# Pacing the x-tile loads on the sync queue with a sliding window over earlier loads

A Trainium2 kernel in raw Bass, reviewed for correctness before it was run.

## The reference

~~~python
import numpy as np
import jax
import jax.numpy as jnp
def _softmax(x, axis=-1):
    return jax.nn.softmax(x, axis=axis)
def _gelu(x):
    return jax.nn.gelu(x, approximate=True)
def _silu(x):
    return jax.nn.silu(x)
def _sigmoid(x):
    return jax.nn.sigmoid(x)
def _layernorm(x, axis=-1, eps=1e-05):
    m = jnp.mean(x, axis=axis, keepdims=True)
    v = jnp.var(x, axis=axis, keepdims=True)
    return (x - m) / jnp.sqrt(v + eps)
def _scatter_add(tgt, idx, src, axis=0):
    return tgt.at[idx].add(src)
def _segment_sum(src, seg, n):
    return jax.ops.segment_sum(src, seg, n)
kernel_name = 'mk_conv_seq_d2_conv_nchw16_r2_356d16'
def setup_inputs(seed: int=0):
    np.random.seed(seed)
    _w = jnp.asarray
    def _rec_inputs():
        import jax
        import jax.numpy as jnp
        _gk = jax.random.key(seed)
        x = -7.109e-05 + 0.9999 * jax.random.normal(jax.random.fold_in(_gk, 1), (1, 16, 1024, 1024), jnp.float32)
        return x
    x = _rec_inputs()
    def _L0_conv_setup():
        import jax, jax.numpy as jnp
        import numpy as np
        EPS = 1e-06
        key = jax.random.key(seed)
        k0, k1, k2 = jax.random.split(key, 3)
        B, H, S, MW = (1, 16, 1024, 32)
        x = jax.random.normal(k0, (B, H, S, S), dtype=jnp.float32)
        W1 = jax.random.normal(k1, (1, MW), dtype=jnp.float32)
        b1 = jnp.zeros((MW,), dtype=jnp.float32)
        W2 = jax.random.normal(k2, (MW, H), dtype=jnp.float32) * (1.0 / np.sqrt(MW))
        b2 = jnp.zeros((H,), dtype=jnp.float32)
        c = jnp.float32(0.1)
        L_multiplier = jnp.float32(1.0)
        init_L = jnp.float32(512.0)
        return {'x': x, 'W1': W1, 'b1': b1, 'W2': W2, 'b2': b2, 'c': c, 'L_multiplier': L_multiplier, 'init_L': init_L}
    _L0_conv_all = _L0_conv_setup()
    _L0_conv_in = {k: v for k, v in _L0_conv_all.items() if k in ('W1', 'b1', 'W2', 'b2', 'c', 'L_multiplier', 'init_L')}
    del _L0_conv_all
    def _L1_conv_setup():
        import jax, jax.numpy as jnp
        import numpy as np
        B, N, T, S = (1, 16, 1024, 1024)
        G, I = (1, 2)
        M = N // G
        key = jax.random.key(seed)
        ks = jax.random.split(key, 8)
        return {'inputs': jax.random.normal(ks[0], (B, N, T, S), dtype=jnp.float32), 'qw1': jax.random.normal(ks[1], (B, T, G, I, M), dtype=jnp.float32) * 0.05, 'qw2': jax.random.normal(ks[2], (B, T, G, I, M), dtype=jnp.float32) * 0.05, 'kw1': jax.random.normal(ks[3], (B, S, G, I, M), dtype=jnp.float32) * 0.05, 'kw2': jax.random.normal(ks[4], (B, S, G, I, M), dtype=jnp.float32) * 0.05, 'qdd': jax.random.normal(ks[5], (B, T, G, M), dtype=jnp.float32) * 0.05, 'kdd': jax.random.normal(ks[6], (B, S, G, M), dtype=jnp.float32) * 0.05, 'w': jax.random.normal(ks[7], (G, M, M), dtype=jnp.float32) * 0.02}
    _L1_conv_all = _L1_conv_setup()
    _L1_conv_in = {k: v for k, v in _L1_conv_all.items() if k in ('qw1', 'qw2', 'kw1', 'kw2', 'qdd', 'kdd', 'w')}
    del _L1_conv_all
    return {'x': x, 'L0_conv_W1': _L0_conv_in['W1'], 'L0_conv_b1': _L0_conv_in['b1'], 'L0_conv_W2': _L0_conv_in['W2'], 'L0_conv_b2': _L0_conv_in['b2'], 'L0_conv_c': _L0_conv_in['c'], 'L0_conv_L_multiplier': _L0_conv_in['L_multiplier'], 'L0_conv_init_L': _L0_conv_in['init_L'], 'L1_conv_qw1': _L1_conv_in['qw1'], 'L1_conv_qw2': _L1_conv_in['qw2'], 'L1_conv_kw1': _L1_conv_in['kw1'], 'L1_conv_kw2': _L1_conv_in['kw2'], 'L1_conv_qdd': _L1_conv_in['qdd'], 'L1_conv_kdd': _L1_conv_in['kdd'], 'L1_conv_w': _L1_conv_in['w']}
def reference(x, L0_conv_W1, L0_conv_b1, L0_conv_W2, L0_conv_b2, L0_conv_c, L0_conv_L_multiplier, L0_conv_init_L, L1_conv_qw1, L1_conv_qw2, L1_conv_kw1, L1_conv_kw2, L1_conv_qdd, L1_conv_kdd, L1_conv_w):
    import jax
    import jax.numpy as jnp
    def _L0_conv_ref(x, W1, b1, W2, b2, c, L_multiplier, init_L):
        import jax, jax.numpy as jnp
        import numpy as np
        EPS = 1e-06
        S = x.shape[-1]
        idx = jnp.arange(S)
        rel = jnp.tril(idx[:, None] - idx[None, :]).astype(jnp.float32)
        threshold = jnp.abs(L_multiplier * init_L)
        pos = jnp.maximum(rel.max(axis=-1), threshold)[:, None]
        nd = jnp.log(jnp.abs(c * rel) + 1.0) / (jnp.log(jnp.abs(c * pos) + 1.0) + EPS)
        nd = nd.astype(x.dtype)
        h = jax.nn.relu(nd[..., None] * W1[0] + b1)
        bias = jnp.einsum('qkm,mh->qkh', h, W2) + b2
        return x + bias.transpose(2, 0, 1)[None]
    def _L1_conv_ref(inputs, qw1, qw2, kw1, kw2, qdd, kdd, w):
        import jax, jax.numpy as jnp
        import numpy as np
        B, N, T, S = (1, 16, 1024, 1024)
        G, I = (1, 2)
        M = N // G
        b, n, t, s = inputs.shape
        g, m = (w.shape[0], w.shape[1])
        x = inputs.reshape(b, g, m, t, s)
        wi = w + jnp.eye(m, dtype=w.dtype)
        ret = jnp.einsum('BGMTS,GMN->BGNTS', x, wi)
        hq = jnp.einsum('BGMTS,BTGIM->BGITS', x, qw1)
        ret = ret + jnp.einsum('BGITS,BTGIM->BGMTS', hq, qw2)
        hk = jnp.einsum('BGMTS,BSGIM->BGITS', x, kw1)
        ret = ret + jnp.einsum('BGITS,BSGIM->BGMTS', hk, kw2)
        ret = ret + jnp.einsum('BGMTS,BTGM->BGMTS', x, qdd)
        ret = ret + jnp.einsum('BGMTS,BSGM->BGMTS', x, kdd)
        return ret.reshape(b, n, t, s)
    def _gn(v, G=8, eps=1e-05):
        B_, C_, H_, W_ = v.shape
        g = v.reshape(B_, G, C_ // G, H_, W_)
        m = jnp.mean(g, axis=(2, 3, 4), keepdims=True)
        s = jnp.var(g, axis=(2, 3, 4), keepdims=True)
        return ((g - m) / jnp.sqrt(s + eps)).reshape(v.shape)
    def _ln_c(v, eps=1e-06):
        m = jnp.mean(v, axis=1, keepdims=True)
        s = jnp.var(v, axis=1, keepdims=True)
        return (v - m) / jnp.sqrt(s + eps)
    def _ln_t(v, eps=1e-05):
        m = jnp.mean(v, axis=-1, keepdims=True)
        s = jnp.var(v, axis=-1, keepdims=True)
        return (v - m) / jnp.sqrt(s + eps)
    def _to_tokens(v):
        B_, C_, H_, W_ = v.shape
        return v.reshape(B_, C_, H_ * W_).transpose(0, 2, 1)
    def _from_tokens(t, like):
        B_, C_, H_, W_ = like.shape
        return t.transpose(0, 2, 1).reshape(B_, C_, H_, W_)
    x = _L0_conv_ref(x, L0_conv_W1, L0_conv_b1, L0_conv_W2, L0_conv_b2, L0_conv_c, L0_conv_L_multiplier, L0_conv_init_L)
    x = _L1_conv_ref(x, L1_conv_qw1, L1_conv_qw2, L1_conv_kw1, L1_conv_kw2, L1_conv_qdd, L1_conv_kdd, L1_conv_w)
    return x
_drawn_inputs = setup_inputs
def setup_inputs(seed=0):
    import zlib
    import numpy as np
    out = dict(_drawn_inputs(seed))
    spreads = {'L0_conv_b1': (0.0, 0.1), 'L0_conv_b2': (0.0, 0.1)}
    factors = {'L1_conv_qw1': 4.033, 'L1_conv_qw2': 4.011, 'L1_conv_kw1': 3.98, 'L1_conv_kw2': 3.996}
    for name, (base, spread) in spreads.items():
        noise = np.random.default_rng([zlib.crc32(name.encode()), seed]).standard_normal(out[name].shape)
        drawn = base * np.exp(spread * noise) if base else spread * noise
        out[name] = jnp.asarray(drawn.astype(out[name].dtype))
    for name, factor in factors.items():
        out[name] = (out[name] * factor).astype(out[name].dtype)
    return out
~~~

## The kernel before

This version passed the check below.

~~~python
import concourse.bass as bass
from concourse import mybir
F32 = mybir.dt.float32
ALU = mybir.AluOpType
ACT = mybir.ActivationFunctionType
P = 128
H = 16
S = 1024
W = 128
BLOCKS = S // W
GS = 2
GROUPS = BLOCKS // GS
GP = H * GS
HID = 32
SLOTS = P // HID
ROWS = 8
COLS = ROWS * W
COL_TILES = W // ROWS
BANK = 512
REGION_TILES = (8,) + (15,) * 8
REGIONS = len(REGION_TILES)
FIRST_TILE = [sum(REGION_TILES[:k]) for k in range(REGIONS)]
ALL_TILES = S // ROWS
HALF_TILES = ALL_TILES // 2
HOME_TILES = max(REGION_TILES)
HOMES = 3
STORE_PIECES = {8: (2, 3, 3), 15: (2, 3, 3, 3, 4)}
LOAD_PIECES = {8: (1, 3, 4), 15: (1, 3, 3, 3, 4, 1)}
PORTIONS = (3, 3, 2)
LAST_PORTIONS = (2, 2)
CHUNK = 32
CHUNK_TILES = CHUNK // ROWS
CHUNKS = S // CHUNK
A_RING = 2
UNIT = 16
UNIT_TILES = UNIT // ROWS
UNITS = S // UNIT
A_UNIT = H * GS * UNIT
RING = 3
SETUP_TILES = 4
TURN_AT = 4
PART = S // 2
TABLE = S + W - 1
DMA = 16
BLOCK_ORDER = (0, 4, 1, 5, 2, 6, 3, 7)
PER_PIECE = BLOCKS * DMA
EPS = 1e-6
SMALL_SCRATCH = 256
def build(nc, x, W1, b1, W2, b2, c, L_mult, init_L, qw1, qw2, kw1, kw2, qdd, kdd, w, out):
    a_mats = nc.dram_tensor("a_mats", (CHUNKS, H, H, CHUNK), F32, kind="Internal").ap()
    b_mats = nc.dram_tensor("b_mats", (BLOCKS, H, H, W), F32, kind="Internal").ap()
    late_scales = nc.dram_tensor("late_scales", (P, PART), F32, kind="Internal").ap()
    from contextlib import ExitStack
    with ExitStack() as ctx:
        def sb(name, shape):
            return ctx.enter_context(nc.sbuf_tensor(name, shape, F32))
        def sem(name):
            return ctx.enter_context(nc.semaphore(name))
        homes = sb("homes", [P, HOMES * HOME_TILES * COLS])
        mats_b = sb("mats_b", [P, GS * H * W])
        mats_in = sb("mats_in", [P, A_RING * H * CHUNK])
        mats_a = sb("mats_a", [P, 2 * A_UNIT])
        own_block = sb("own_block", [P, GS])
        hidden = sb("hidden", [P, RING, COLS])
        log_table = sb("log_table", [P, TABLE])
        row_scale = sb("row_scale", [P, PART])
        w2_blocks = sb("w2_blocks", [P, 2, P // 2])
        w1_col = sb("w1_col", [P, 1])
        b1_col = sb("b1_col", [P, 1])
        b2_col = sb("b2_col", [P, 2])
        relu_b1 = sb("relu_b1", [P, 1])
        zero_col = sb("zero_col", [P, 1])
        slot_col = sb("slot_col", [P, 1])
        c_col = sb("c_col", [P, 1])
        thr_col = sb("thr_col", [P, 3])
        spare_0 = homes[:, (REGION_TILES[0] + 1) * COLS:HOME_TILES * COLS]
        spare_2 = homes[:, (2 * HOME_TILES + REGION_TILES[0]) * COLS:HOMES * HOME_TILES * COLS]
        comp = {"a": spare_2[:, 0:2048], "b": spare_2[:, 2048:4096]}
        term = {"a": spare_0[:, 0:2048], "b": spare_2[:, 4096:6144]}
        turned = term
        first = {"a": spare_2[:, 6144:6400], "b": spare_2[:, 6400:6656]}
        second = {"a": spare_2[:, 6656:6912], "b": spare_2[:, 6912:7168]}
        diag = {"a": spare_0[:, 2048:2176], "b": spare_0[:, 2176:2304]}
        w_eye = spare_0[:, 2304:2560]
        ident = spare_0[:, 2560:2688]
        w2_rows = spare_0[:, 2688:2704]
        scale_late = spare_0[:, 2816:2816 + PART]
        main = ctx.enter_context(nc.psum_tensor("main", [P, 2, COLS], F32))
        bias = ctx.enter_context(nc.psum_tensor("bias", [P, 2, COLS], F32))
        weights_in = {"a": sem("weights_in_a"), "b": sem("weights_in_b")}
        consts_in = sem("consts_in")
        w2_in = sem("w2_in")
        w1_in = sem("w1_in")
        b2_in = sem("b2_in")
        zeroed = sem("zeroed")
        mats_zeroed = sem("mats_zeroed")
        own_made = sem("own_made")
        indices_made = sem("indices_made")
        ident_made = sem("ident_made")
        dve_step = sem("dve_step")
        w2_placed = sem("w2_placed")
        logs_wanted = sem("logs_wanted")
        logs_made = sem("logs_made")
        tables_made = sem("tables_made")
        comp_made = sem("comp_made")
        scales_out = sem("scales_out")
        scales_in = sem("scales_in")
        mats_out = {"a": sem("mats_out_a"), "b": sem("mats_out_b")}
        relu_b1_made = sem("relu_b1_made")
        table_loaded = sem("table_loaded")
        const_bias_made = sem("const_bias_made")
        const_bias_read = sem("const_bias_read")
        x_in = [sem(f"x_in{i}") for i in range(6)]
        a_in = [sem(f"a_in{i}") for i in range(A_RING)]
        unit_ready = sem("unit_ready")
        b_in = sem("b_in")
        nd_ready = sem("nd_ready")
        hidden_ready = sem("hidden_ready")
        hidden_used = sem("hidden_used")
        y_ready = sem("y_ready")
        y_const_ready = sem("y_const_ready")
        main_ready = sem("main_ready")
        main_taken = [sem(f"main_taken{i}") for i in range(2)]
        out_done = [sem(f"out_done{i}") for i in range(5)]
        def tile_of(k, T):
            return FIRST_TILE[k] + T
        def groups_of(u):
            return 1 if u < HALF_TILES else 2
        def hidden_index(u, g):
            return u + max(0, u - HALF_TILES) + g
        def hidden_tile(u, g):
            return hidden[:, hidden_index(u, g) % RING, :]
        def turned_tile(part, half):
            return half if part == "b" else 2 + TURN_AT + half
        def b_tile(k, C):
            if k == 0:
                return 2 + C + (2 if C >= TURN_AT else 0)
            return SETUP_TILES + FIRST_TILE[k] + COL_TILES * k + C
        def a_tile(k, T):
            return SETUP_TILES + FIRST_TILE[k] + COL_TILES * (k + 1) + T
        def a_tile_of(u):
            k = max(r for r in range(REGIONS) if FIRST_TILE[r] <= u)
            return a_tile(k, u - FIRST_TILE[k])
        def emptied(i):
            return main_taken[i % 2], i // 2 + 1
        def bias_step(k, T):
            return 1 + T * (COL_TILES + REGION_TILES[k] - 3) // (REGION_TILES[k + 1] - 1)
        def bias_tile_at(k, s):
            if k + 1 < REGIONS:
                for T in range(REGION_TILES[k + 1]):
                    if bias_step(k, T) == s:
                        return T
            return None
        def place_of_row(u):
            k = max(r for r in range(REGIONS) if FIRST_TILE[r] <= u)
            return k, COL_TILES + u - FIRST_TILE[k]
        def place_of_bias(u):
            k = max(r for r in range(REGIONS) if FIRST_TILE[r] <= u)
            return (k - 1, bias_step(k - 1, u - FIRST_TILE[k])) if k else (-1, u)
        def place_of_unit(w):
            return place_of_row((w - 1) * UNIT_TILES - 1) if w >= 2 else (0, COL_TILES - 4)
        def chunk_behind(u):
            if u == 0:
                return A_RING
            v, odd = divmod(u + 2 * CHUNK_TILES + 1, CHUNK_TILES)
            return v if odd == 0 and A_RING < v < CHUNKS else None
        def steps(k):
            return range(COL_TILES + REGION_TILES[k])
        def piece_start(sizes, i):
            return sum(sizes[:i])
        def times(pieces, i, k):
            return sum(i < len(pieces[REGION_TILES[r]]) for r in range(k + 1))
        def store_pieces(k):
            return STORE_PIECES[REGION_TILES[k]]
        def load_pieces(k):
            return LOAD_PIECES[REGION_TILES[k]]
        def piece_of(sizes, T):
            return min(i for i in range(len(sizes)) if T < sum(sizes[:i + 1]))
        def x_landed(k, T):
            i = piece_of(load_pieces(k), T)
            return x_in[i], times(LOAD_PIECES, i, k) * PER_PIECE
        low_half, high_half, whole = slice(0, P // 2), slice(P // 2, P), slice(0, P)
        def y_slot(k, T):
            return k % HOMES * HOME_TILES + T
        def x_slot(k, T):
            return (y_slot(k, T) + 1) % (HOMES * HOME_TILES)
        def mixed_slot(k, T):
            return (k + 2) % HOMES * HOME_TILES + T
        def y_rows(into, k, T, b):
            at = homes[into, y_slot(k, T) * COLS:y_slot(k, T) * COLS + COLS]
            return at.rearrange("p (j s b) -> p b j s", s=W, b=2)[:, b]
        def x_rows(of, k, T, b):
            at = homes[of, x_slot(k, T) * COLS:x_slot(k, T) * COLS + COLS]
            return at.rearrange("p (j b s) -> p b j s", s=W, b=2)[:, b]
        def mixed_columns(k, C):
            at = homes[:, mixed_slot(k, 0) * COLS:mixed_slot(k, REGION_TILES[k]) * COLS]
            return at.rearrange("p (t s) -> p t s", s=W)[:, :, C * ROWS:(C + 1) * ROWS]
        def column_sums(k, C):
            half = main[:, b_tile(k, C) % 2, :].rearrange("p (s t) -> p t s", s=ROWS)
            return half[:, 0:REGION_TILES[k] * ROWS, :]
        def of_block(tensor, pitch, b, offset, dims):
            start = (b // GS) * GP + b % GS
            return bass.AP(tensor, start * pitch + offset, [[GS * pitch, H]] + dims)
        def home_rows(b, slot, n):
            return of_block(homes, HOMES * HOME_TILES * COLS, b, slot * COLS, [[W, n], [1, W]])
        def store_block(eng, k, i, b):
            T, n = piece_start(store_pieces(k), i), store_pieces(k)[i] * ROWS
            t0 = tile_of(k, T) * ROWS
            return eng.dma_start(out[0, :, t0:t0 + n, b * W:(b + 1) * W], home_rows(b, mixed_slot(k, T), n))
        def is_last(k, i):
            return i == len(store_pieces(k)) - 1
        def portions_of(k, i):
            return LAST_PORTIONS if is_last(k, i) else PORTIONS
        def portion_blocks(k, i, p):
            sizes = portions_of(k, i)
            return BLOCK_ORDER[sum(sizes[:p]):sum(sizes[:p + 1])]
        def portions_at(k, s):
            found = []
            for r, step in ((k - 1, s + REGION_TILES[k - 1] if k else -1), (k, s - COL_TILES)):
                if r < 0:
                    continue
                for i in range(len(store_pieces(r))):
                    p = step - piece_start(store_pieces(r), i + 1)
                    if 0 <= p < len(portions_of(r, i)):
                        found.append((r, i, p))
            return found
        def rank_one(eng, part, i, dst):
            shape = [P, BLOCKS, H, H]
            u = first[part].rearrange("p (b i m) -> p b i m", b=BLOCKS, i=2)[:, :, i, :]
            v = second[part].rearrange("p (b i m) -> p b i m", b=BLOCKS, i=2)[:, :, i, :]
            return eng.tensor_tensor(dst.rearrange("p (b m n) -> p b m n", b=BLOCKS, m=H),
                                     u.unsqueeze(3).to_broadcast(shape), v.unsqueeze(2).to_broadcast(shape), ALU.mult)
        def diagonal(ap, blocks):
            return bass.AP(ap.tensor, ap.offset, [list(ap.ap[0]), [H * H, blocks], [H + 1, H]])
        block = ctx.enter_context(nc.Block())
        @block.sync
        def _(sp):
            def load_compact(part, v1, v2, vd):
                for dst, src in ((first[part], v1), (second[part], v2)):
                    sp.dma_start(dst.rearrange("p (b i) -> p b i", b=BLOCKS),
                                 src.rearrange("o (b p) g i m -> p (o b) (g i m)", p=P)).then_inc(weights_in[part], DMA)
                sp.dma_start(diag[part].rearrange("p (b m) -> p b m", b=BLOCKS),
                             vd.rearrange("o (b p) g m -> p (o b) (g m)", p=P)).then_inc(weights_in[part], DMA)
            def load_x(k, i):
                T, n = piece_start(load_pieces(k), i), load_pieces(k)[i]
                if k >= 1 and T + 1 >= HOME_TILES:
                    sp.wait_ge(out_done[0], times(STORE_PIECES, 0, k - 1) * PER_PIECE)
                elif k >= 2 and T + 1 < REGION_TILES[k - 2]:
                    left = piece_of(store_pieces(k - 2), min(T + n, REGION_TILES[k - 2] - 1))
                    sp.wait_ge(out_done[left], times(STORE_PIECES, left, k - 2) * PER_PIECE)
                t0 = tile_of(k, T) * ROWS
                for b in BLOCK_ORDER:
                    sp.dma_start(home_rows(b, x_slot(k, T), n * ROWS),
                                 x[0, :, t0:t0 + n * ROWS, b * W:(b + 1) * W]).then_inc(x_in[i], DMA)
            def load_mats_a(v):
                if v >= A_RING:
                    sp.wait_ge(unit_ready, (v - A_RING + 1) * (CHUNK // UNIT))
                for g in range(GROUPS):
                    src = bass.AP(a_mats.tensor, v * H * H * CHUNK, [[H * CHUNK, H], [0, GS], [1, H * CHUNK]])
                    sp.dma_start(mats_in[GP * g:GP * (g + 1), v % A_RING * H * CHUNK:(v % A_RING + 1) * H * CHUNK], src)\
                        .then_inc(a_in[v % A_RING], DMA)
            def load_mats_b():
                for b in range(BLOCKS):
                    sp.dma_start(of_block(mats_b, GS * H * W, b, b % GS * W, [[GS * W, H], [1, W]]),
                                 b_mats[b]).then_inc(b_in, DMA)
            def save_mats(part):
                for half in range(2):
                    taken, count = emptied(turned_tile(part, half))
                    sp.wait_ge(taken, count)
                    src = turned[part][:, half * COLS:(half + 1) * COLS]
                    m = slice(half * (H // 2), (half + 1) * (H // 2))
                    if part == "b":
                        dst = b_mats[:, m].rearrange("b m n j -> (m n) b j")
                        src = src.rearrange("p (b j) -> p b j", b=BLOCKS)
                    else:
                        dst = a_mats[:, m].rearrange("v m n e -> (m n) v e")
                        src = src.rearrange("p (v e) -> p v e", e=CHUNK)
                    sp.dma_start(dst, src).then_inc(mats_out[part], DMA)
            load_compact("b", kw1, kw2, kdd)
            load_x(0, 0)
            load_compact("a", qw1, qw2, qdd)
            sp.dma_start(w_eye, w.rearrange("g m n -> g (m n)").partition_broadcast(P)).then_inc(weights_in["a"], DMA)
            load_x(0, 1)
            load_x(0, 2)
            save_mats("b")
            sp.wait_ge(mats_out["b"], 2 * DMA)
            sp.wait_ge(mats_zeroed, 1)
            load_mats_b()
            for i in range(3):
                load_x(1, i)
            save_mats("a")
            load_x(1, 3)
            sp.wait_ge(mats_out["a"], 2 * DMA)
            for v in range(A_RING):
                load_mats_a(v)
            load_x(1, 4)
            sp.wait_ge(tables_made, 3)
            sp.dma_start(late_scales, scale_late).then_inc(scales_out, DMA)
            loaded = [3, 5] + [0] * (REGIONS - 2)
            for k in range(REGIONS):
                while k + 1 < REGIONS and loaded[k + 1] < 5:
                    load_x(k + 1, loaded[k + 1])
                    loaded[k + 1] += 1
                if k == 2:
                    sp.wait_ge(scales_out, DMA)
                    sp.wait_ge(nd_ready, PART // 2 // ROWS)
                    sp.dma_start(row_scale[:, 0:PART // 2], late_scales[:, 0:PART // 2]).then_inc(scales_in, DMA)
                if k == 4:
                    sp.wait_ge(nd_ready, PART // ROWS)
                    sp.dma_start(row_scale[:, PART // 2:], late_scales[:, PART // 2:]).then_inc(scales_in, DMA)
                for T in range(REGION_TILES[k]):
                    v = chunk_behind(tile_of(k, T))
                    if v is not None:
                        load_mats_a(v)
                    if k + 1 < REGIONS and T == min(6, REGION_TILES[k] - 4):
                        load_x(k + 1, 5)
                    if k + 2 < REGIONS and T in (7, 10, 13):
                        load_x(k + 2, loaded[k + 2])
                        loaded[k + 2] += 1
                last = len(store_pieces(k)) - 1
                taken, count = emptied(a_tile(k, REGION_TILES[k] - 1))
                sp.wait_ge(taken, count)
                for b in BLOCK_ORDER[sum(LAST_PORTIONS):]:
                    store_block(sp, k, last, b).then_inc(out_done[last], DMA)
            for i in range(5):
                sp.wait_ge(out_done[i], times(STORE_PIECES, i, REGIONS - 1) * PER_PIECE)
        @block.gpsimd
        def _(pool):
            nc.gpsimd.iota(log_table[:], pattern=[[1, TABLE]], base=-(W - 1), channel_multiplier=0,
                           allow_small_or_imprecise_dtypes=True).then_inc(indices_made, 1)
            pool.wait_ge(indices_made, 1)
            for q in range(SLOTS):
                nc.gpsimd.iota(slot_col[HID * q:HID * (q + 1), :], pattern=[[1, 1]], base=W * q,
                               channel_multiplier=0, allow_small_or_imprecise_dtypes=True).then_inc(indices_made, 1)
            pool.wait_ge(indices_made, SLOTS + 1)
            nc.gpsimd.memset(ident, 0.0).then_inc(ident_made, 1)
            pool.wait_ge(ident_made, 1)
            nc.gpsimd.affine_select(out=ident, in_=ident, compare_op=ALU.not_equal, fill=1.0, base=0,
                                    pattern=[[-1, P]], channel_multiplier=1).then_inc(ident_made, 1)
            pool.wait_ge(ident_made, 2)
            pool.wait_ge(tables_made, 1)
            pool.wait_ge(logs_made, 2)
            pool.wait_ge(own_made, 1)
            tile_of_hidden = [u for u in range(ALL_TILES) for g in range(groups_of(u))]
            spread = 0
            def spread_unit(w):
                v, half = divmod(w, CHUNK // UNIT)
                pool.wait_ge(a_in[v % A_RING], (v // A_RING + 1) * GROUPS * DMA)
                if w >= 2:
                    pool.wait_ge(main_ready, a_tile_of((w - 1) * UNIT_TILES - 1) + 1)
                rows = mats_in[:, v % A_RING * H * CHUNK:(v % A_RING + 1) * H * CHUNK]\
                    .rearrange("p (n e) -> p n e", n=H)[:, :, half * UNIT:(half + 1) * UNIT]
                nc.gpsimd.tensor_tensor(
                    mats_a[:, w % 2 * A_UNIT:(w % 2 + 1) * A_UNIT].rearrange("p (n b e) -> p n b e", n=H, b=GS),
                    rows.unsqueeze(2).to_broadcast([P, H, GS, UNIT]),
                    bass.AP(own_block, 0, [[GS, P], [0, H], [1, GS], [0, UNIT]]), ALU.mult).then_inc(unit_ready, 1)
            for u in range(ALL_TILES):
                t0 = u * ROWS
                if t0 == W:
                    pool.wait_ge(tables_made, 2)
                if t0 == PART:
                    pool.wait_ge(scales_in, DMA)
                if t0 == PART + PART // 2:
                    pool.wait_ge(scales_in, 2 * DMA)
                for g in range(groups_of(u)):
                    h = hidden_index(u, g)
                    while h >= RING and spread < UNITS and place_of_unit(spread) <= place_of_bias(tile_of_hidden[h - RING]):
                        spread_unit(spread)
                        spread += 1
                    if h >= RING:
                        pool.wait_ge(hidden_used, h - RING + 1)
                    logs = log_table[:, t0 - SLOTS * W * g:t0 - SLOTS * W * g + ROWS]
                    scales = row_scale[:, t0 % PART:t0 % PART + ROWS]
                    nc.gpsimd.tensor_tensor(
                        hidden_tile(u, g).rearrange("p (j s) -> p j s", j=ROWS),
                        bass.AP(logs.tensor, logs.offset, [list(logs.ap[0]), [1, ROWS], [1, W]]),
                        bass.AP(scales.tensor, scales.offset, [list(scales.ap[0]), [1, ROWS], [0, W]]),
                        ALU.mult).then_inc(nd_ready, 1)
            while spread < UNITS:
                spread_unit(spread)
                spread += 1
        @block.scalar
        def _(act):
            act.dma_start(c_col[:], c.partition_broadcast(P)).then_inc(consts_in, DMA)
            act.dma_start(thr_col[:, 0:1], L_mult.partition_broadcast(P)).then_inc(consts_in, DMA)
            act.dma_start(thr_col[:, 1:2], init_L.partition_broadcast(P)).then_inc(consts_in, DMA)
            for col, vector in ((w1_col, W1), (b1_col, b1)):
                act.dma_start(col[:, 0:1], bass.AP(vector.tensor, vector.offset, [[0, SLOTS], [1, HID], [1, 1]]))\
                    .then_inc(w1_in, DMA)
            act.dma_start(w2_rows[:], bass.AP(W2.tensor, W2.offset, [[0, SLOTS], [H, HID], [1, H]])).then_inc(w2_in, DMA)
            for g in range(GROUPS):
                act.dma_start(b2_col[GP * g:GP * (g + 1), 0:1],
                              bass.AP(b2.tensor, b2.offset, [[1, H], [0, GS], [1, 1]])).then_inc(b2_in, DMA)
            act.wait_ge(zeroed, 1)
            nc.scalar.activation(relu_b1[:], zero_col[:], ACT.Ln, bias=1.0).then_inc(table_loaded, 1)
            act.wait_ge(logs_wanted, 1)
            nc.scalar.activation(row_scale[:, 0:W], row_scale[:, 0:W], ACT.Ln, bias=1.0, scale=c_col[:, 0:1])\
                .then_inc(logs_made, 1)
            act.wait_ge(logs_wanted, 2)
            nc.scalar.activation(log_table[:], log_table[:], ACT.Ln, bias=1.0, scale=c_col[:, 0:1]).then_inc(logs_made, 1)
            for part in (row_scale[:, W:], scale_late):
                nc.scalar.activation(part, part, ACT.Ln, bias=1.0, scale=c_col[:, 0:1]).then_inc(logs_made, 1)
            act.wait_ge(w1_in, 2 * DMA)
            act.wait_ge(table_loaded, 1)
            nc.scalar.activation(relu_b1[:], b1_col[:], ACT.Relu).then_inc(relu_b1_made, 1)
            nc.scalar.activation(mats_b[:], zero_col[:].to_broadcast([P, GS * H * W]), ACT.Copy)\
                .then_inc(mats_zeroed, 1)
            def make_hidden(u):
                for g in range(groups_of(u)):
                    act.wait_ge(nd_ready, hidden_index(u, g) + 1)
                    nc.scalar.activation(hidden_tile(u, g), hidden_tile(u, g), ACT.Relu, bias=b1_col[:, 0:1])\
                        .then_inc(hidden_ready, 1)
            def add_const_bias(k, T):
                if groups_of(tile_of(k, T)) == 2:
                    return
                landed, count = x_landed(k, T)
                act.wait_ge(landed, count)
                if tile_of(k, T):
                    act.wait_ge(y_const_ready, tile_of(k, T))
                for b in range(2):
                    add = nc.scalar.activation(y_rows(high_half, k, T, b), x_rows(high_half, k, T, b),
                                               ACT.Identity, bias=b2_col[high_half, 1:2])
                add.then_inc(y_const_ready, 1)
            def take_turned(part):
                for half in range(2):
                    i = turned_tile(part, half)
                    act.wait_ge(main_ready, i + 1)
                    nc.scalar.activation(turned[part][:, half * COLS:(half + 1) * COLS], main[:, i % 2, :], ACT.Copy)\
                        .then_inc(main_taken[i % 2], 1)
            def take_b(k, C):
                if k == 1 and C == 0:
                    act.wait_ge(mats_out["a"], 2 * DMA)
                    act.wait_ge(scales_out, DMA)
                act.wait_ge(main_ready, b_tile(k, C) + 1)
                nc.scalar.activation(mixed_columns(k, C), column_sums(k, C), ACT.Copy)\
                    .then_inc(main_taken[b_tile(k, C) % 2], 1)
            for T in range(REGION_TILES[0]):
                make_hidden(tile_of(0, T))
                if T == 0:
                    act.wait_ge(const_bias_read, 1)
                add_const_bias(0, T)
                if T == 2:
                    take_turned("b")
            for k in range(REGIONS):
                if k + 1 < REGIONS:
                    make_hidden(tile_of(k + 1, 0))
                for s in steps(k):
                    for r, i, p in portions_at(k, s):
                        if p == 0:
                            taken, count = emptied(a_tile(r, piece_start(store_pieces(r), i + 1) - 1))
                            act.wait_ge(taken, count)
                        for b in portion_blocks(r, i, p):
                            store_block(act, r, i, b).then_inc(out_done[i], DMA)
                    if s == TURN_AT and k == 0:
                        take_turned("a")
                    if s < COL_TILES and (k == 0 or s % 2 == 0):
                        take_b(k, s)
                    T = bias_tile_at(k, s)
                    if T is not None:
                        if T + 1 < REGION_TILES[k + 1]:
                            make_hidden(tile_of(k + 1, T + 1))
                        add_const_bias(k + 1, T)
            r = REGIONS - 1
            for i in range(len(store_pieces(r))):
                for p in range(len(portions_of(r, i))):
                    if piece_start(store_pieces(REGIONS - 1), i + 1) + p >= REGION_TILES[REGIONS - 1]:
                        if p == 0:
                            taken, count = emptied(a_tile(REGIONS - 1, piece_start(store_pieces(REGIONS - 1), i + 1) - 1))
                            act.wait_ge(taken, count)
                        for b in portion_blocks(r, i, p):
                            store_block(act, REGIONS - 1, i, b).then_inc(out_done[i], DMA)
        @block.vector
        def _(dve):
            counted = [0]
            def step(instruction):
                counted[0] += 1
                instruction.then_inc(dve_step, 1)
                dve.wait_ge(dve_step, counted[0])
            def absolute(ap):
                return dve.scalar_tensor_tensor(out=ap, in0=ap, scalar=-1.0, in1=ap, op0=ALU.mult, op1=ALU.max)
            dve.memset(zero_col[:], 0.0).then_inc(zeroed, 1)
            dve.memset(w2_blocks[:], 0.0).then_inc(zeroed, 1)
            dve.wait_ge(consts_in, 3 * DMA)
            step(absolute(c_col[:]))
            step(dve.tensor_tensor(thr_col[:, 2:3], thr_col[:, 0:1], thr_col[:, 1:2], ALU.mult))
            step(absolute(thr_col[:, 2:3]))
            dve.wait_ge(indices_made, SLOTS + 1)
            dve.tensor_scalar(row_scale[:, 0:W], log_table[:, W - 1:2 * W - 1], thr_col[:, 2:3], None, ALU.max)\
               .then_inc(logs_wanted, 1)
            step(dve.tensor_scalar(row_scale[:, W:], log_table[:, 2 * W - 1:W - 1 + PART], thr_col[:, 2:3], None, ALU.max))
            step(dve.tensor_scalar(scale_late, log_table[:, W - 1 + PART:], thr_col[:, 2:3], None, ALU.max))
            dve.tensor_scalar(log_table[:], log_table[:], slot_col[:, 0:1], 0.0, ALU.subtract, ALU.max)\
               .then_inc(logs_wanted, 1)
            def compact(part):
                dve.wait_ge(weights_in[part], DMA * (3 + (part == "a")))
                if part == "a":
                    eye = diagonal(w_eye, 1)
                    step(dve.tensor_scalar(eye, eye, 1.0, None, ALU.add))
                rank_one(dve, part, 0, comp[part])
                step(rank_one(dve, part, 1, term[part]))
                step(dve.tensor_tensor(comp[part], comp[part], term[part], ALU.add))
                if part == "a":
                    blocks = comp[part].rearrange("p (b f) -> p b f", b=BLOCKS)
                    step(dve.tensor_tensor(blocks, blocks, w_eye.unsqueeze(1).to_broadcast([P, BLOCKS, H * H]), ALU.add))
                on = diagonal(comp[part], BLOCKS)
                dve.tensor_tensor(on, on, diag[part].rearrange("p (b m) -> p b m", b=BLOCKS), ALU.add)\
                   .then_inc(comp_made, 1)
            def invert(scales):
                step(dve.tensor_scalar(scales, scales, EPS, None, ALU.add))
                step(dve.reciprocal(scales, scales))
                dve.tensor_scalar(scales, scales, w1_col[:, 0:1], None, ALU.mult).then_inc(tables_made, 1)
            dve.wait_ge(logs_made, 1)
            dve.wait_ge(w1_in, 2 * DMA)
            invert(row_scale[:, 0:W])
            dve.wait_ge(ident_made, 2)
            dve.tensor_reduce(own_block[:], ident.rearrange("p (q b) -> p b q", b=GS), mybir.AxisListType.X, ALU.add)\
               .then_inc(own_made, 1)
            dve.wait_ge(w2_in, DMA)
            dve.wait_ge(zeroed, 2)
            for q in range(SLOTS):
                at = q // GS * GP + q % GS
                rows_q = w2_rows[HID * q:HID * (q + 1), :]
                dve.tensor_copy(bass.AP(w2_blocks, HID * q * P + at, [[P, HID], [P // 2, 2], [GS, H]]),
                                rows_q.unsqueeze(1).to_broadcast([HID, 2, H])).then_inc(w2_placed, 1)
            compact("b")
            dve.wait_ge(b2_in, GROUPS * DMA)
            step(dve.tensor_copy(b2_col[:, 1:2], b2_col[:, 0:1]))
            dve.wait_ge(const_bias_made, 1)
            dve.tensor_tensor(b2_col[P // 2:, 1:2], b2_col[P // 2:, 0:1], bias[P // 2:, 1, 0:1], ALU.add)\
               .then_inc(const_bias_read, 1)
            dve.wait_ge(const_bias_read, 1)
            def take_b(k, C):
                if k == 1 and C == 1:
                    dve.wait_ge(mats_out["a"], 2 * DMA)
                    dve.wait_ge(scales_out, DMA)
                dve.wait_ge(main_ready, b_tile(k, C) + 1)
                dve.tensor_copy(mixed_columns(k, C), column_sums(k, C)).then_inc(main_taken[b_tile(k, C) % 2], 1)
            def finish_tile(k, T):
                if T == 0:
                    for C in range(COL_TILES - 2, COL_TILES):
                        taken, count = emptied(b_tile(k, C))
                        dve.wait_ge(taken, count)
                i = a_tile(k, T)
                dve.wait_ge(main_ready, i + 1)
                at = homes[:, mixed_slot(k, T) * COLS:mixed_slot(k, T + 1) * COLS]
                dve.tensor_tensor(at, main[:, i % 2, :], at, ALU.add).then_inc(main_taken[i % 2], 1)
            def falling(u, b, first_partition, partitions):
                return bass.AP(bias, first_partition * 2 * COLS + u % 2 * COLS + b * BANK + W - 1,
                               [[2 * COLS, partitions], [W, ROWS // 2], [-1, W]])
            def add_bias(k, T):
                u = tile_of(k, T)
                landed, count = x_landed(k, T)
                dve.wait_ge(landed, count)
                if u:
                    dve.wait_ge(y_ready, u)
                if u == HALF_TILES:
                    dve.wait_ge(y_const_ready, HALF_TILES)
                dve.wait_ge(hidden_used, hidden_index(u, groups_of(u) - 1) + 1)
                both = groups_of(u) == 2
                rows = whole if both else low_half
                for b in range(2):
                    add = dve.scalar_tensor_tensor(
                        out=y_rows(rows, k, T, b), in0=falling(u, b, 0 if both else b * (P // 2), P if both else P // 2),
                        scalar=b2_col[rows, 0:1], in1=x_rows(rows, k, T, b), op0=ALU.add, op1=ALU.add)
                add.then_inc(y_ready, 1)
            for T in range(REGION_TILES[0]):
                add_bias(0, T)
            compact("a")
            dve.wait_ge(logs_made, 4)
            for k in range(REGIONS):
                for s in steps(k):
                    if s >= COL_TILES:
                        finish_tile(k, s - COL_TILES)
                    elif k and not (s % 2 == 0):
                        take_b(k, s)
                    T = bias_tile_at(k, s)
                    if T is not None:
                        add_bias(k + 1, T)
                    if k == 0 and T == 1:
                        invert(row_scale[:, W:])
                    if k == 0 and T == 3:
                        invert(scale_late)
        @block.tensor
        def _(pe):
            def transposes(part):
                pe.wait_ge(comp_made, 1 + (part == "a"))
                for half in range(2):
                    i = turned_tile(part, half)
                    if i >= 2:
                        taken, count = emptied(i - 2)
                        pe.wait_ge(taken, count)
                    for b in range(BLOCKS):
                        at = (2 * b + half) * P
                        mm = pe.transpose(main[:, i % 2, b * P:(b + 1) * P], comp[part][:, at:at + P], ident)
                    mm.then_inc(main_ready, 1)
            pe.wait_ge(ident_made, 2)
            pe.wait_ge(w2_placed, SLOTS)
            pe.wait_ge(relu_b1_made, 1)
            pe.matmul(bias[high_half, 1, 0:1], w2_blocks[:, 1, :], relu_b1[:, 0:1], start=True, stop=True)\
              .then_inc(const_bias_made, 1)
            pe.wait_ge(const_bias_read, 1)
            def of_group(g):
                return slice(GP * g, GP * (g + 1))
            def staggered(j, g):
                return (j + (ROWS // 2) * (g % 2)) % ROWS
            def a_weights(g, w, row):
                pitch = 2 * A_UNIT
                return bass.AP(mats_a, GP * g * pitch + w % 2 * A_UNIT + row, [[pitch, GP], [UNIT, GP]])
            def b_weights(g, col):
                return bass.AP(mats_b, GP * g * GP * W + col, [[GP * W, GP], [W, GP]])
            def y_row(k, T, g, j):
                at = y_slot(k, T) * COLS + j // 2 * 2 * W
                return homes[of_group(g), at:at + 2 * W].rearrange("p (s b) -> p s b", b=2)[:, :, j % 2]
            def y_column(k, g, col):
                rows = homes[of_group(g), y_slot(k, 0) * COLS:y_slot(k, REGION_TILES[k]) * COLS]
                return rows.rearrange("p (j s b) -> p j s b", s=W, b=2)[:, :, col, :]
            def a_rows(k, T):
                i = a_tile(k, T)
                w, part = divmod(tile_of(k, T), UNIT_TILES)
                pe.wait_ge(unit_ready, w + 1)
                taken, count = emptied(i - 2)
                pe.wait_ge(taken, count)
                for n in range(ROWS):
                    for g in range(GROUPS):
                        j = staggered(n, g)
                        mm = pe.matmul(main[of_group(g), i % 2, j * W:(j + 1) * W], a_weights(g, w, part * ROWS + j),
                                       y_row(k, T, g, j), start=True, stop=True)
                mm.then_inc(main_ready, 1)
            def b_columns(k, C):
                i = b_tile(k, C)
                taken, count = emptied(i - 2)
                pe.wait_ge(taken, count)
                for n in range(ROWS):
                    for g in range(GROUPS):
                        j = staggered(n, g)
                        mm = pe.matmul(main[of_group(g), i % 2, j * W:j * W + REGION_TILES[k] * ROWS],
                                       b_weights(g, C * ROWS + j), y_column(k, g, C * ROWS + j), start=True, stop=True)
                mm.then_inc(main_ready, 1)
            def bias_tile(u):
                if u >= 2:
                    pe.wait_ge(y_ready, u - 1)
                groups = groups_of(u)
                pe.wait_ge(hidden_ready, hidden_index(u, groups - 1) + 1)
                for b in range(2):
                    for g in range(groups):
                        into = low_half if (g if groups == 2 else b) == 0 else high_half
                        rows = hidden_tile(u, g).rearrange("p (j b s) -> p b j s", s=W, b=2)[:, b]
                        mm = pe.matmul(bias[into, u % 2, b * BANK:(b + 1) * BANK], w2_blocks[:, g, :], rows,
                                       start=True, stop=True)
                        if b == 1:
                            mm.then_inc(hidden_used, 1)
            for T in range(REGION_TILES[0]):
                if T == 2:
                    transposes("b")
                bias_tile(tile_of(0, T))
            for k in range(REGIONS):
                pe.wait_ge(y_ready, tile_of(k, REGION_TILES[k]))
                if FIRST_TILE[k] < HALF_TILES:
                    pe.wait_ge(y_const_ready, min(HALF_TILES, tile_of(k, REGION_TILES[k])))
                if k == 0:
                    pe.wait_ge(b_in, PER_PIECE)
                for s in steps(k):
                    if k == 0 and s == TURN_AT:
                        transposes("a")
                    if s < COL_TILES:
                        b_columns(k, s)
                    else:
                        a_rows(k, s - COL_TILES)
                    T = bias_tile_at(k, s)
                    if T is not None:
                        bias_tile(tile_of(k + 1, T))
_INS = ["x", "L0_conv_W1", "L0_conv_b1", "L0_conv_W2", "L0_conv_b2", "L0_conv_c", "L0_conv_L_multiplier",
        "L0_conv_init_L", "L1_conv_qw1", "L1_conv_qw2", "L1_conv_kw1", "L1_conv_kw2", "L1_conv_qdd", "L1_conv_kdd",
        "L1_conv_w"]
def kernel(**inputs):
    import numpy as np
    import concourse.bacc as bacc
    from concourse.bass_utils import run_bass_kernel_spmd
    nc = bacc.Bacc("TRN2", target_bir_lowering=False, num_devices=1, dynamic_dma_scratch_size=SMALL_SCRATCH)
    arrays, args = {}, []
    for name in _INS:
        a = np.ascontiguousarray(inputs[name])
        if a.ndim < 2 and a.size == 1:
            a = a.reshape(1, 1)
        arrays[f"in_{name}"] = a
        args.append(nc.dram_tensor(f"in_{name}", a.shape, mybir.dt.from_np(a.dtype), kind="ExternalInput").ap())
    result = nc.dram_tensor("out_mixed", (1, H, S, S), F32, kind="ExternalOutput").ap()
    build(nc, *args, result)
    r = run_bass_kernel_spmd(nc, [arrays], core_ids=[0])
    return r.results[0]["out_mixed"]
~~~

## The change

The sync engine used to issue all eight block loads of an x piece back to back, which fills the DMA engines ahead of stores and matrix loads. The change keeps a running list, `begun`, of every x load with its semaphore and the count that semaphore reaches when the load lands. From region 2 onward, each new load first waits for the load `WINDOW` = 4 places earlier, so only a few x loads are outstanding at a time. Addresses, consumers and piece semaphores stay as they were.

~~~diff
--- before.py
+++ after.py
@@ -25,8 +25,9 @@
 HOME_TILES = max(REGION_TILES)
 HOMES = 3
 STORE_PIECES = {8: (2, 3, 3), 15: (2, 3, 3, 3, 4)}
 LOAD_PIECES = {8: (1, 3, 4), 15: (1, 3, 3, 3, 4, 1)}
+WINDOW = 4
 PORTIONS = (3, 3, 2)
 LAST_PORTIONS = (2, 2)
 CHUNK = 32
 CHUNK_TILES = CHUNK // ROWS
@@ -240,17 +241,22 @@
                     sp.dma_start(dst.rearrange("p (b i) -> p b i", b=BLOCKS),
                                  src.rearrange("o (b p) g i m -> p (o b) (g i m)", p=P)).then_inc(weights_in[part], DMA)
                 sp.dma_start(diag[part].rearrange("p (b m) -> p b m", b=BLOCKS),
                              vd.rearrange("o (b p) g m -> p (o b) (g m)", p=P)).then_inc(weights_in[part], DMA)
+            begun = []
             def load_x(k, i):
                 T, n = piece_start(load_pieces(k), i), load_pieces(k)[i]
                 if k >= 1 and T + 1 >= HOME_TILES:
                     sp.wait_ge(out_done[0], times(STORE_PIECES, 0, k - 1) * PER_PIECE)
                 elif k >= 2 and T + 1 < REGION_TILES[k - 2]:
                     left = piece_of(store_pieces(k - 2), min(T + n, REGION_TILES[k - 2] - 1))
                     sp.wait_ge(out_done[left], times(STORE_PIECES, left, k - 2) * PER_PIECE)
                 t0 = tile_of(k, T) * ROWS
-                for b in BLOCK_ORDER:
+                for nth, b in enumerate(BLOCK_ORDER):
+                    begun.append((x_in[i], (times(LOAD_PIECES, i, k) - 1) * PER_PIECE + (nth + 1) * DMA))
+                    if k >= 2:
+                        landed, count = begun[-1 - WINDOW]
+                        sp.wait_ge(landed, count)
                     sp.dma_start(home_rows(b, x_slot(k, T), n * ROWS),
                                  x[0, :, t0:t0 + n * ROWS, b * W:(b + 1) * W]).then_inc(x_in[i], DMA)
             def load_mats_a(v):
                 if v >= A_RING:
~~~

## The check

The check is the build for the chip, then a run in the instruction-level simulator with its race detector on. The run must end, and the outputs must be finite and agree with the reference within bounds. The ways it can end:

A. it passes
B. a data race: two accesses to the same memory (SBUF, PSUM or DRAM) that nothing orders, a PSUM bank conflict among them
C. a semaphore race: a wait that different increments can meet, or an increment or clear that is not ordered with a wait and can change what the wait sees
D. deadlock or hang: instructions wait on each other for ever, whether the build finds the cycle, the simulator stops, or the run times out
E. NaN or inf turns up in an output or on the way
F. wrong values: finite, but they differ from the reference by more than the check allows
G. a read of memory that was never written or still holds another tile's data, or an access out of bounds
H. the build refuses the kernel: no space, an operand or instruction that the hardware rules do not allow, or a check of the builder such as low-precision accumulation
I. the chip stops the program with an error

## The review, before the run

Only `load_x` changed. No address, shape, dtype or arithmetic differs from the version that passed, so the review turns on the new waits.

**Index and length of `begun`.** The current load is appended first, so `begun[-1 - WINDOW]` is the load four places earlier. Regions 0 and 1 append without waiting: 3·8 + 6·8 = 72 entries exist before `load_x(2, 0)`. The index is safe.

**Counts.** `(times(LOAD_PIECES, i, k) - 1) * PER_PIECE + (nth + 1) * DMA` is the issue-order total on `x_in[i]`. `x_in[3]` to `x_in[5]` start at region 1, and `times` skips region 0 for them. Regions are issued in ascending order for each i. The target is always reached.

**Deadlock.** Every new wait names a load that SP has already issued, and an issued DMA needs nothing further from SP. The older `out_done` waits precede the loop and are unchanged. No cycle is added.

**Data ordering.** The waits only delay loads, so no earlier edge is lost. Consumers still use `x_landed`, which waits for a whole piece, `times(...) * PER_PIECE`. Slot reuse still rests on `out_done`. Values and PSUM use are untouched.

**What the new waits observe.** All eight loads of a piece increment one semaphore, `x_in[i]`. With base B = (times−1)·128, a piece in region 2 or later runs as follows:
- nth 0 to 3 are issued after waits on the previous piece's entries 4 to 7, with targets 80, 96, 112 and 128 above that piece's base.
- nth 4 waits for `x_in[i] >= B + 16`. Loads 0, 1, 2 and 3 may all be in flight on that semaphore, and any of them can supply the 16.
- nth 5 waits for B + 32 with loads 0 to 4 possibly outstanding. nth 6 and nth 7 repeat the pattern.

Nothing orders those loads against each other. The Trainium skill's "DMA: Bandwidth & Descriptors" page says completion is not FIFO per issuing engine. It also says a cumulative wait on a semaphore shared by in-flight DMAs can pass on a later DMA's increments. B + 16 could even be made of a few engine increments from each of four loads. The wait therefore does not establish that the load named in `begun` has landed.

**First occurrence.** `load_x(2, 0)` takes its first target from entry nth 4 of `load_x(1, 5)`: `x_in[5] >= 80`. Region 1 is not paced, so all eight of those loads may be in flight, and any five can reach 80. The preceding `out_done[0]` wait covers region 0's first store piece. That piece follows `finish_tile` step 18, while `add_bias(1, 14)`, a consumer of that x piece, is at step 22. Nothing earlier settles the order.

**Contrast with the rest of the kernel.** Elsewhere a DMA semaphore is waited on only at the full total of a whole group of DMAs:
- `weights_in`, `b_in`, `mats_out` and whole pieces of `x_in` and `out_done` use full totals.
- `a_in` has one semaphore per ring slot.
- `scales_in` gets its second increment only after a chain through region 3's last tile, by which time Pool has passed the first wait.

The new code is the first to wait inside a group of concurrent increments.

Whether this harms data is a separate question: it does not, since the early pass only loosens the pacing. A detector that rejects ambiguous waits would still stop the program. The remaining way to pass is a detector that treats one queue's loads as completing in order, or ignores waits guarding no data.

Least trust: `sp.wait_ge(landed, count)` with a partial count on a shared `x_in[i]`.

Chances: A 21%, B 2%, C 72%, D 2%, E 0.5%, F 1%, G 0.5%, H 0.5%, I 0.5%.

Forecast: C

## The result

The version failed with a semaphore race.

~~~text
SemaphoreRace: SP (I-178) waits for semaphore $130 x_in5 >= 80, which can be met by SP (I-163) (incremented it to 16), SP (I-164) (incremented it to 32), SP (I-165) (incremented it to 48), SP (I-166) (incremented it to 64), SP (I-167) (incremented it to 80) and also by SP (I-166) (incremented it to 64), SP (I-167) (incremented it to 80), SP (I-168) (incremented it to 96), SP (I-169) (incremented it to 112), SP (I-170) (incremented it to 128): on hardware the wait may pass after either.
~~~

## The repair

A later version passed the same check. Against the failing version:

~~~diff
--- before.py
+++ after.py
@@ -26,7 +26,9 @@
 HOMES = 3
 STORE_PIECES = {8: (2, 3, 3), 15: (2, 3, 3, 3, 4)}
 LOAD_PIECES = {8: (1, 3, 4), 15: (1, 3, 3, 3, 4, 1)}
-WINDOW = 4
+PAIRS = 4
+OPEN_PAIRS = 4
+MIXING_PAIRS = 2
 PORTIONS = (3, 3, 2)
 LAST_PORTIONS = (2, 2)
 CHUNK = 32
@@ -111,7 +113,7 @@
         table_loaded = sem("table_loaded")
         const_bias_made = sem("const_bias_made")
         const_bias_read = sem("const_bias_read")
-        x_in = [sem(f"x_in{i}") for i in range(6)]
+        x_in = [sem(f"x_in{q}") for q in range(PAIRS)]
         a_in = [sem(f"a_in{i}") for i in range(A_RING)]
         unit_ready = sem("unit_ready")
         b_in = sem("b_in")
@@ -177,9 +179,14 @@
             return LOAD_PIECES[REGION_TILES[k]]
         def piece_of(sizes, T):
             return min(i for i in range(len(sizes)) if T < sum(sizes[:i + 1]))
-        def x_landed(k, T):
+        LOAD_ORDER = [(0, 0), (0, 1), (0, 2)] + [(1, i) for i in range(6)]
+        for k in range(2, REGIONS):
+            LOAD_ORDER += [(k, i) for i in range(6)]
+        def wait_for_x(eng, k, T):
             i = piece_of(load_pieces(k), T)
-            return x_in[i], times(LOAD_PIECES, i, k) * PER_PIECE
+            if T == piece_start(load_pieces(k), i):
+                for landed in x_in:
+                    eng.wait_ge(landed, (LOAD_ORDER.index((k, i)) + 1) * GS * DMA)
         low_half, high_half, whole = slice(0, P // 2), slice(P // 2, P), slice(0, P)
         def y_slot(k, T):
             return k % HOMES * HOME_TILES + T
@@ -242,7 +249,6 @@
                                  src.rearrange("o (b p) g i m -> p (o b) (g i m)", p=P)).then_inc(weights_in[part], DMA)
                 sp.dma_start(diag[part].rearrange("p (b m) -> p b m", b=BLOCKS),
                              vd.rearrange("o (b p) g m -> p (o b) (g m)", p=P)).then_inc(weights_in[part], DMA)
-            begun = []
             def load_x(k, i):
                 T, n = piece_start(load_pieces(k), i), load_pieces(k)[i]
                 if k >= 1 and T + 1 >= HOME_TILES:
@@ -251,13 +257,13 @@
                     left = piece_of(store_pieces(k - 2), min(T + n, REGION_TILES[k - 2] - 1))
                     sp.wait_ge(out_done[left], times(STORE_PIECES, left, k - 2) * PER_PIECE)
                 t0 = tile_of(k, T) * ROWS
-                for nth, b in enumerate(BLOCK_ORDER):
-                    begun.append((x_in[i], (times(LOAD_PIECES, i, k) - 1) * PER_PIECE + (nth + 1) * DMA))
-                    if k >= 2:
-                        landed, count = begun[-1 - WINDOW]
-                        sp.wait_ge(landed, count)
-                    sp.dma_start(home_rows(b, x_slot(k, T), n * ROWS),
-                                 x[0, :, t0:t0 + n * ROWS, b * W:(b + 1) * W]).then_inc(x_in[i], DMA)
+                for q in range(PAIRS):
+                    earlier = LOAD_ORDER.index((k, i)) * PAIRS + q - (OPEN_PAIRS if k < 2 else MIXING_PAIRS)
+                    if earlier >= 0:
+                        sp.wait_ge(x_in[earlier % PAIRS], (earlier // PAIRS + 1) * GS * DMA)
+                    for b in BLOCK_ORDER[q * GS:(q + 1) * GS]:
+                        sp.dma_start(home_rows(b, x_slot(k, T), n * ROWS),
+                                     x[0, :, t0:t0 + n * ROWS, b * W:(b + 1) * W]).then_inc(x_in[q], DMA)
             def load_mats_a(v):
                 if v >= A_RING:
                     sp.wait_ge(unit_ready, (v - A_RING + 1) * (CHUNK // UNIT))
@@ -419,8 +425,7 @@
             def add_const_bias(k, T):
                 if groups_of(tile_of(k, T)) == 2:
                     return
-                landed, count = x_landed(k, T)
-                act.wait_ge(landed, count)
+                wait_for_x(act, k, T)
                 if tile_of(k, T):
                     act.wait_ge(y_const_ready, tile_of(k, T))
                 for b in range(2):
@@ -555,8 +560,7 @@
                                [[2 * COLS, partitions], [W, ROWS // 2], [-1, W]])
             def add_bias(k, T):
                 u = tile_of(k, T)
-                landed, count = x_landed(k, T)
-                dve.wait_ge(landed, count)
+                wait_for_x(dve, k, T)
                 if u:
                     dve.wait_ge(y_ready, u)
                 if u == HALF_TILES:
~~~

## Which parts matter

Each of these was run through the same check:

- the repair without its part at lines 114 to 114 (from `x_in = [sem(f"x_in{i}") for i in range(6)]`) of the failing version: deadlocked ("DeadlockException: Deadlock detected! / simulate(): machine quiescent with 52 timeline(s) still parked — deadlock: /   core 0 I-1566: parked on SemWait { wait: SyncWait { sync_type: semaphore, id: 129, ant_name: Some("x_in4"), wait_mode: sem_ge_imm, wait_value: Some(32), wait_reg: None }, receive_overhead_ns: 4 }")
- the repair without its part at lines 245 to 245 (from `begun = []`) of the failing version: passed the check

## Why

**The lines.** All eight block loads of one x piece increment one semaphore:

`x[0, :, t0:t0 + n * ROWS, b * W:(b + 1) * W]).then_inc(x_in[i], DMA)`

The change waits inside that group. It records `(times(LOAD_PIECES, i, k) - 1) * PER_PIECE + (nth + 1) * DMA` for each load and later runs `landed, count = begun[-1 - WINDOW]` and `sp.wait_ge(landed, count)`. That count names one load only if loads complete in issue order, and nothing orders them.

**How the message comes about.** In SP's region loop at k = 0, `load_x(1, 5)` is issued at T = min(6, 8 - 4) = 4 and `load_x(2, 0)` at T = 7. `load_x(2, 0)` is the first call with `k >= 2`, so it makes the first new wait.

With its own entry appended, `begun[-5]` is entry nth = 4 of `load_x(1, 5)`. Region 0 has only three load pieces, so `times(LOAD_PIECES, 5, 1)` is 1 and the target is 0·128 + 5·16 = 80 on `x_in[5]`. That is the tool's `x_in5 >= 80`.

I-163 to I-170 are the eight loads of that piece, counting to 16 through 128. Region 1 is not paced, so all eight can be in flight. The first five reach 80, and so do I-166 to I-170. Both printed sets contain I-167, the fifth load; but nothing orders the eight, so I-163 to I-166 with I-168 reach 80 too, and then the wait passes while the fifth load has not landed. Later waits such as B + 16 inside a piece have the same shape, but the run stopped before reporting any.

**What the repair does.** The new `load_x` body gives each pair of blocks its own semaphore, `then_inc(x_in[q], DMA)`, so a piece adds 32 to each of four. Every wait uses a full pair total, `(earlier // PAIRS + 1) * GS * DMA`.

Since the four semaphores now serve all pieces, a pair must not start while the previous pair on its semaphore is open. Number the pairs by load order.
- With `OPEN_PAIRS`, pair p waits for p − 4 directly.
- With `MIXING_PAIRS`, pair p waits for p − 2, and p − 2 had already waited for p − 4 (pairs 36 and 37 excepted, see below).

This is why regions 0 and 1 are paced too. It is a cure: the wait now shows that the named pair has landed. `wait_for_x` and `LOAD_ORDER` carry the consumers over to the new counting.

**What the part runs say.**
- With six semaphores kept, the program deadlocked on `x_in4` at 32. `wait_for_x` loops over every entry of `x_in`, and its target for piece (0, 0) is 1·32. Loads increment only `x_in[q]` with q below 4, so no instruction holds an increment for that waiter. This part keeps the count of semaphores consistent; the deadlock is not the original fault.
- With `begun = []` kept, the check passed, so that deletion is mere tidying.

The load loop and the consumer waits were not run apart.

**Not settled.** At the switch between windows, pair 36 (`load_x(2, 0)`, q = 0) waits for pair 34 on `x_in[2]`. No wait of SP's names pair 32, the earlier one on `x_in[0]`, before pair 36 starts; pair 37 stands the same way to pair 33 on `x_in[1]`. If pair 32 were still open then, the consumers' wait for piece (1, 5), `x_in[0]` at 288, could be met by one load of each pair. The repaired version passed; what orders pair 32 before pair 36 is not shown.

## On a chip

The wait could pass early on a chip: the Trainium skill's page "DMA: Bandwidth & Descriptors" says in-flight DMAs that share a semaphore can fill each other's counts. By the code the harm would be only looser pacing, because consumers still wait for whole pieces through `x_landed` and slot reuse still rests on `out_done`, as in the earlier version that passed without this pacing. No chip run is shown.

## The review in hindsight

The review was right. The deciding step was to list what can be outstanding on `x_in[i]` at each new wait. It found the first occurrence exactly, `x_in[5] >= 80` with eight unpaced loads "and any five can reach 80", and the tool printed that wait with two such sets of five. It also kept the ambiguity of the wait apart from harm to data.

One step was thin. "Nothing earlier settles the order" rested on the `out_done[0]` wait alone. At T = 7 SP first runs `load_mats_a(4)`, which waits for `unit_ready` at 6. That leads through Pool's unit 5 to PE's `a_rows(0, 7)` at step 23, later than the step 22 at which the piece is consumed. The chain had to be followed: `a_rows(0, 7)` waits for `unit_ready` at 4 and for `finish_tile(0, 5)`, from step 21, and `bias_tile(22)` needs `y_ready` at 21, so neither proves that the piece landed. The conclusion stands, but the review did not close that route.

"`finish_tile` step 18" is also loose: the two tiles are finished at steps 16 and 17, and ACT issues their stores from step 18.

## What to carry to other kernels

When a change adds a wait on a DMA semaphore, list every DMA that may be in flight on it at that point, leave out those not started before the counted total has been seen, and check that the target is the total of the rest, on top of what was counted before them. A partial count over concurrent DMAs does not name a particular one, even when all were issued from one engine in order. To pace loads with a window, give each group its own semaphore, wait for its full total, and do not start the next group on it before that total has been seen. When the number of semaphores changes, recount every loop that waits on all of them, since a semaphore that nothing increments parks its waiter for ever.
